# A change to a kernel

A Trainium2 kernel in Tile for eight cores. Each change is traced through the code before it is run; then its result is given, and at the end why.

## The inputs

From the reference program:

~~~python
kernel_name = 'mk_adj_resnorm_d2_adj_r2_b7542e'
~~~

The reference program's inputs, by name, type and shape, before any split over the cores:

~~~text
x: bfloat16 [8192, 128]
adj: bfloat16 [8192, 8192]
L0_gnn_weight: bfloat16 [128, 128]
L1_gnn_W_msg: bfloat16 [128, 128]
L1_gnn_b_msg: bfloat16 [128]
L1_gnn_W_ih: bfloat16 [384, 128]
L1_gnn_W_hh: bfloat16 [384, 128]
L1_gnn_b_ih: bfloat16 [384]
L1_gnn_b_hh: bfloat16 [384]
~~~

## The kernel

This version passes the check below.

~~~python
import concourse.bass as bass
import concourse.tile as tile
from concourse import mybir
from concourse.masks import make_identity
BF = mybir.dt.bfloat16
F32 = mybir.dt.float32
U32 = mybir.dt.uint32
ALU = mybir.AluOpType
ACTF = mybir.ActivationFunctionType
ENG = mybir.EngineType
N = 8192
NB = 8
P = 128
CA = 6
ORDER = [0, 4, 1, 5, 2, 6, 3, 7]
def input_shard_spec():
    return {
        "x": (("core_a", "core_b", "hbm"), None),
        "adj": (("core_a", "core_b", "hbm"), None),
    }
def kernel(tc, ins, outs):
    nc = tc.nc
    x, adj = ins["x"], ins["adj"]
    out = outs[0]
    groups = [list(range(8))]
    with (
        tc.tile_pool(name="big", bufs=1) as big,
        tc.tile_pool(name="cst", bufs=1) as cst,
        tc.tile_pool(name="sm", bufs=4) as sm,
    ):
        AT = big.tile([P, 32, 1024, 2], BF, name="AT")
        ATu = AT[:].rearrange("p a i e -> p a (i e)").bitcast(U32)
        DSP = [big.tile([P, 8, 2, P], BF, name=f"DSP{k}") for k in range(4)]
        X1 = [big.tile([P, 8, P], BF, name=f"X1_{b}") for b in range(NB)]
        def DS(b):
            k, e = divmod(b, 2)
            return DSP[k][:, :, e, :]
        with tc.collective(
            replica_groups=groups,
            shared_outs=[t[:] for t in DSP + X1],
            sems=21,
        ) as cc:
            stage_cm = tc.tile_pool(name="stage", bufs=5)
            stage = stage_cm.__enter__()
            stages = {}
            av = adj[:, :].rearrange(
                "(s k r e) (c z l) -> s k e z r c l", s=4, k=4, e=2, c=8, z=4
            )
            def load(b, s):
                k, e = divmod(b, 2)
                st = stage.tile([P, 2048], BF, name="st")
                for g in range(4):
                    nc.sync.dma_start(
                        out=st[32 * g : 32 * g + 32, :].rearrange("p (c l) -> p c l", c=8),
                        in_=av[s, k, e, g],
                    )
                stages[(b, s)] = st
            for s in range(4):
                load(0, s)
            xo = cst.tile([P, NB, P], BF, name="xo")
            for g in range(4):
                nc.scalar.dma_start(
                    out=xo[32 * g : 32 * g + 32, :, :].rearrange("p (k e) f -> p k (e f)", e=2),
                    in_=x[g * 256 : (g + 1) * 256, :].rearrange("(k q e) f -> q k (e f)", k=4, e=2),
                )
            w0 = cst.tile([P, P], BF, name="w0")
            nc.gpsimd.dma_start(out=w0[:], in_=ins["L0_gnn_weight"][:, :])
            ident = cst.tile([P, P], BF, name="ident")
            make_identity(nc, ident[:])
            ones = cst.tile([P, 1], BF, name="ones")
            nc.gpsimd.memset(ones[:], 1.0)
            mhalf = cst.tile([P, 1], F32, name="mhalf")
            nc.gpsimd.memset(mhalf[:], -0.5)
            epsl = cst.tile([P, 1], F32, name="epsl")
            nc.gpsimd.memset(epsl[:], 1e-5)
            epsd = cst.tile([P, 1], F32, name="epsd")
            nc.gpsimd.memset(epsd[:], 1e-6)
            zer = cst.tile([P, 512], BF, name="zer")
            nc.gpsimd.memset(zer[:], 0.0)
            sel = cst.tile([P, 4, P], F32, name="sel")
            nc.gpsimd.memset(sel[:], 0.0)
            wr = cst.tile([P, 7, P], BF, name="wr")
            nc.gpsimd.dma_start(out=wr[:, 0, :], in_=ins["L1_gnn_W_msg"][:, :])
            nc.gpsimd.dma_start(
                out=wr[:, 1:4, :], in_=ins["L1_gnn_W_ih"][:, :].rearrange("(t g) f -> g t f", t=3)
            )
            nc.gpsimd.dma_start(
                out=wr[:, 4:7, :], in_=ins["L1_gnn_W_hh"][:, :].rearrange("(t g) f -> g t f", t=3)
            )
            br = cst.tile([P, 7], BF, name="br")
            with nc.allow_non_contiguous_dma(reason="small bias vectors"):
                nc.gpsimd.dma_start(
                    out=br[:, 0:1], in_=ins["L1_gnn_b_msg"][:].rearrange("(g o) -> g o", o=1)
                )
                nc.gpsimd.dma_start(
                    out=br[:, 1:4], in_=ins["L1_gnn_b_ih"][:].rearrange("(t g) -> g t", t=3)
                )
                nc.gpsimd.dma_start(
                    out=br[:, 4:7], in_=ins["L1_gnn_b_hh"][:].rearrange("(t g) -> g t", t=3)
                )
            jj = cst.tile([P, 32], F32, name="jj")
            nc.vector.tensor_reduce(
                out=jj[:], in_=ident[:].rearrange("p (g r) -> p r g", g=4),
                axis=mybir.AxisListType.X, op=ALU.add,
            )
            for s in range(4):
                nc.vector.tensor_copy(out=sel[:, s, 32 * s : 32 * s + 32], in_=jj[:])
            wT = cst.tile([P, 7, P], BF, name="wT")
            S = cst.tile([P, NB, P], BF, name="S")
            dso = cst.tile([P, NB, P], BF, name="dso")
            dv = cst.tile([P, NB], F32, name="dv")
            x1o = cst.tile([P, NB, P], BF, name="x1o")
            pair = cst.tile([P, 2, NB, P], BF, name="pair")
            x1T, oo = pair[:, 0], pair[:, 1]
            junk = pair[:].rearrange("p t b f -> p (t b f)")[:, 0 : CA * 256]
            bias = cst.tile([P, 7], F32, name="bias")
            brz = cst.tile([P, 3], F32, name="brz")
            dummy = cst.tile([P, 1], F32, name="dummy")
            ov = out[:, :].rearrange("(c z k q e) f -> z k q c (e f)", c=8, z=4, k=4, e=2)
            with (
                tc.tile_pool(name="pp", bufs=1, space=bass.MemoryType.PSUM) as pp,
                tc.manual_schedule(engines={ENG.PE, ENG.DVE, ENG.Activation, ENG.Pool}),
            ):
                bk = [pp.tile([P, 512], F32, name=f"bk{i}") for i in range(8)]
                bb = [t[:].bitcast(BF).rearrange("p (b f) -> p b f", f=P) for t in bk]
                def acc(rb):
                    return bk[rb // 4][:, (rb % 4) * P : (rb % 4 + 1) * P]
                nc.scalar.activation(out=dummy[:], in_=epsl[:], func=ACTF.Sqrt)
                for h in range(2):
                    nc.tensor.matmul(
                        bk[h][:], lhsT=zer[:, 0:P], rhs=zer[:],
                        start=True, stop=False, skip_group_check=True,
                    )
                def support_in():
                    xT = stage.tile([P, NB, P], BF, name="xT", bufs=1)
                    for q in range(NB):
                        nc.tensor.transpose(bb[4][:, q, :], xo[:, q, :], ident[:])
                    nc.vector.tensor_copy(out=xT[:], in_=bb[4])
                    for q in range(NB):
                        nc.tensor.matmul(
                            bk[5 + q // 4][:, (q % 4) * P : (q % 4 + 1) * P],
                            lhsT=xT[:, q, :], rhs=w0[:],
                            start=(q % 4 == 0), stop=(q % 4 == 3), skip_group_check=True,
                        )
                def support_out():
                    for h, op in enumerate([nc.scalar.copy, nc.vector.tensor_copy]):
                        op(out=S[:, 4 * h : 4 * h + 4, :].rearrange("p b f -> p (b f)"), in_=bk[5 + h][:])
                def weights_in():
                    for w in range(7):
                        nc.tensor.transpose(bb[4][:, w, :], wr[:, w, :], ident[:])
                def weights_out():
                    nc.vector.tensor_copy(out=wT[:], in_=bb[4][:, 0:7, :])
                    nc.gpsimd.tensor_copy(out=bias[:], in_=br[:])
                    nc.gpsimd.tensor_tensor(
                        out=brz[:, 0:2], in0=bias[:, 1:3], in1=bias[:, 4:6], op=ALU.add
                    )
                    nc.gpsimd.tensor_scalar(
                        out=brz[:, 2:3], in0=brz[:, 1:2], scalar1=-1.0, scalar2=None, op0=ALU.mult
                    )
                def ATs(ck, e, b):
                    return AT[:, ck, b * P : (b + 1) * P, e]
                def mm(rb, jb):
                    k, e = divmod(jb, 2)
                    for R in range(8):
                        nc.tensor.matmul(
                            acc(rb), lhsT=ATs(R * 4 + k, e, rb), rhs=DS(jb)[:, R, :],
                            start=False, stop=(jb == NB - 1 and R == 7), skip_group_check=True,
                        )
                def loop(b):
                    nc.tensor.matmul(
                        acc(b), lhsT=ident[:], rhs=dso[:, b, :],
                        start=False, stop=False, skip_group_check=True,
                    )
                def scale(b):
                    last = b == NB - 1
                    dg = bk[2 + b % 2][:, b // 2 : b // 2 + 1]
                    dd = sm.tile([P, 1], F32, name="dd")
                    nc.scalar.activation(out=dd[:], in_=dg, func=ACTF.Identity, bias=epsd[:])
                    nc.gpsimd.tensor_tensor(out=dv[:, b : b + 1], in0=dd[:], in1=mhalf[:], op=ALU.pow)
                    eng = nc.vector if last else nc.gpsimd
                    eng.tensor_scalar(
                        out=dso[:, b, :], in0=S[:, b, :], scalar1=dv[:, b : b + 1], scalar2=None,
                        op0=ALU.mult,
                    )
                    cc.remote_dma_broadcast_einops(
                        DS(b), dso[:, b, :], remote_sem=cc.sems[b], repeat="R p f -> S p R f"
                    )
                    cc.wait_inc(cc.sems[b], 16, acquire=[DS(b)])
                for b in range(NB):
                    part = sm.tile([P, 4], F32, name="part")
                    for s in range(4):
                        if b:
                            load(b, s)
                        i0 = b * P + 32 * s
                        st = stages[(b, s)]
                        nc.vector.transpose(
                            out=ATu[:, :, i0 : i0 + 32],
                            in_=st[:].bitcast(U32).rearrange("p (a q) -> p a q", a=32),
                        )
                        nc.scalar.activation(
                            out=junk, in_=st[:, 0 : CA * 256], func=ACTF.Copy,
                            accum_out=part[:, s : s + 1],
                        )
                        if b == 0 and s == 1:
                            support_in()
                        if b == 0 and s == 2:
                            support_out()
                        if b == 1 and s == 1:
                            weights_out()
                        if b and s == 0:
                            scale(b - 1)
                    dg = bk[2 + b % 2][:, b // 2 : b // 2 + 1]
                    for s in range(4):
                        nc.tensor.matmul(
                            dg, lhsT=sel[:, s, :], rhs=part[:, s : s + 1],
                            start=(s == 0), stop=False, skip_group_check=True,
                        )
                    for t in range(8 * CA, 64):
                        nc.tensor.matmul(
                            dg, lhsT=ATs(t // 2, t % 2, b), rhs=ones[:],
                            start=False, stop=(t == 63), skip_group_check=True,
                        )
                    if b == 0:
                        weights_in()
                    else:
                        for jb in range(b - 1):
                            mm(b, jb)
                        for rb in range(b + 1):
                            mm(rb, b - 1)
                        loop(b - 1)
                scale(NB - 1)
                loop(NB - 1)
                def finish0(rb, mv, y, sd):
                    rs = sm.tile([P, 1], F32, name="rs")
                    nc.vector.reciprocal(out=rs[:], in_=sd[:])
                    nc.vector.tensor_scalar(
                        out=x1o[:, rb, :], in0=y[:], scalar1=mv[:, 0:1], scalar2=rs[:],
                        op0=ALU.subtract, op1=ALU.mult,
                    )
                    cc.remote_dma_broadcast_einops(
                        X1[rb][:], x1o[:, rb, :], remote_sem=cc.sems[8 + rb], repeat="R p f -> S p R f"
                    )
                    cc.wait_inc(cc.sems[8 + rb], 16, acquire=[X1[rb][:]])
                held = None
                for rb in ORDER:
                    mm(rb, NB - 1)
                    y = sm.tile([P, P], F32, name="y")
                    nc.vector.scalar_tensor_tensor(
                        out=y[:], in0=acc(rb), scalar=dv[:, rb : rb + 1],
                        in1=xo[:, rb, :], op0=ALU.mult, op1=ALU.add,
                    )
                    if held:
                        finish0(*held)
                    st6 = sm.tile([P, 6], F32, name="st6")
                    nc.vector.bn_stats(out=st6[:], in_=y[:])
                    mv = sm.tile([P, 2], F32, name="mv")
                    nc.vector.bn_aggr(out=mv[:], in_=st6[:])
                    sd = sm.tile([P, 1], F32, name="sd")
                    nc.scalar.activation(out=sd[:], in_=mv[:, 1:2], func=ACTF.Sqrt, bias=epsl[:])
                    held = (rb, mv, y, sd)
                finish0(*held)
                nc.scalar.activation(out=dummy[:], in_=epsl[:], func=ACTF.Sigmoid)
                stage_cm.__exit__(None, None, None)
                wk_cm = tc.tile_pool(name="wk", bufs=2)
                wk = wk_cm.__enter__()
                def flip(h):
                    for j in range(4):
                        nc.tensor.transpose(bb[6][:, 4 * h + j, :], x1o[:, 4 * h + j, :], ident[:])
                    nc.scalar.copy(out=x1T[:, 4 * h : 4 * h + 4, :], in_=bb[6][:, 4 * h : 4 * h + 4, :])
                pg = [bk[0], bk[1]]
                ph, pn, pm = bk[2], bk[3], bk[7]
                def hidden(b0, nb):
                    w = nb * P
                    xTc = x1T[:, b0 : b0 + nb, :].rearrange("p b f -> p (b f)")
                    for gi in range(2):
                        nc.tensor.matmul(
                            pg[gi][:, 0:w], lhsT=wT[:, 4 + gi, :], rhs=xTc,
                            start=True, stop=False, skip_group_check=True,
                        )
                    nc.tensor.matmul(ph[:, 0:w], lhsT=wT[:, 6, :], rhs=xTc, start=True, stop=True)
                def gru(b0, nb, ag, o, final):
                    w = nb * P
                    c = slice(o * P, o * P + w)
                    b0 = b0 + o
                    pys = [pm, bk[6]][o % 2]
                    xTc = x1T[:, b0 : b0 + nb, :].rearrange("p b f -> p (b f)")
                    agT = wk.tile([P, 512], BF, name="agT")
                    nc.vector.tensor_copy(out=agT[:, 0:w], in_=ag[:, c])
                    yield
                    nc.tensor.matmul(pys[:, 0:w], lhsT=wT[:, 0, :], rhs=agT[:, 0:w], start=True, stop=True)
                    ms = wk.tile([P, 512], BF, name="ms")
                    nc.scalar.activation(out=ms[:, 0:w], in_=pys[:, 0:w], func=ACTF.Relu, bias=bias[:, 0:1])
                    yield
                    for gi in range(2):
                        nc.tensor.matmul(
                            pg[gi][:, c], lhsT=wT[:, 1 + gi, :], rhs=ms[:, 0:w],
                            start=False, stop=True, skip_group_check=True,
                        )
                    nc.tensor.matmul(
                        pn[:, c], lhsT=wT[:, 3, :], rhs=ms[:, 0:w], start=True, stop=True,
                        skip_group_check=True,
                    )
                    gr = wk.tile([P, 512], BF, name="gr")
                    nc.scalar.activation(out=gr[:, 0:w], in_=pg[0][:, c], func=ACTF.Sigmoid, bias=brz[:, 0:1])
                    t1 = wk.tile([P, 512], F32, name="t1")
                    nc.vector.scalar_tensor_tensor(
                        out=t1[:, 0:w], in0=ph[:, c], scalar=bias[:, 6:7], in1=gr[:, 0:w],
                        op0=ALU.add, op1=ALU.mult,
                    )
                    nc.vector.tensor_tensor(out=t1[:, 0:w], in0=t1[:, 0:w], in1=pn[:, c], op=ALU.add)
                    yield
                    gz = wk.tile([P, 512], BF, name="gz")
                    nc.scalar.activation(out=gz[:, 0:w], in_=pg[1][:, c], func=ACTF.Sigmoid, bias=brz[:, 1:2])
                    nn = wk.tile([P, 512], BF, name="nn")
                    nc.scalar.activation(out=nn[:, 0:w], in_=t1[:, 0:w], func=ACTF.Tanh, bias=bias[:, 3:4])
                    xz = wk.tile([P, 512], BF, name="xz")
                    nc.vector.scalar_tensor_tensor(
                        out=xz[:, 0:w], in0=gz[:, 0:w], scalar=1.0, in1=xTc, op0=ALU.add, op1=ALU.mult,
                    )
                    oz = wk.tile([P, 512], BF, name="oz")
                    nc.vector.tensor_scalar(
                        out=oz[:, 0:w], in0=gz[:, 0:w], scalar1=-1.0, scalar2=1.0,
                        op0=ALU.mult, op1=ALU.add,
                    )
                    yield
                    u = wk.tile([P, 512], BF, name="u")
                    nc.vector.tensor_tensor(out=u[:, 0:w], in0=oz[:, 0:w], in1=nn[:, 0:w], op=ALU.mult)
                    if final and o:
                        nc.scalar.activation(out=dummy[:], in_=epsl[:], func=ACTF.Sqrt)
                    py = pys[:].rearrange("p (b f) -> p b f", f=P)
                    yield
                    for j in range(nb):
                        nc.tensor.matmul(
                            py[:, j, :], lhsT=xz[:, j * P : (j + 1) * P], rhs=ident[:],
                            start=(j == 0), stop=False, skip_group_check=True,
                        )
                    for j in range(nb):
                        nc.tensor.matmul(
                            py[:, j, :], lhsT=u[:, j * P : (j + 1) * P], rhs=ident[:],
                            start=False, stop=True, skip_group_check=True,
                        )
                    mv = sm.tile([P, 4, 2], F32, name="mv4")
                    sx = sm.tile([P, 4, 6], F32, name="sx")
                    for j in range(nb):
                        nc.vector.bn_stats(out=sx[:, j, :], in_=py[:, j, :])
                    for j in range(nb):
                        nc.vector.bn_aggr(out=mv[:, j, :], in_=sx[:, j, :])
                    ve = sm.tile([P, 4], F32, name="ve")
                    rs = sm.tile([P, 4], F32, name="rs4")
                    if final:
                        nc.scalar.activation(out=ve[:, 0:nb], in_=mv[:, 0:nb, 1], func=ACTF.Sqrt, bias=epsl[:])
                        yield
                        nc.vector.reciprocal(out=rs[:, 0:nb], in_=ve[:, 0:nb])
                    else:
                        nc.vector.tensor_scalar(
                            out=ve[:, 0:nb], in0=mv[:, 0:nb, 1], scalar1=1e-5, scalar2=None, op0=ALU.add
                        )
                        nc.gpsimd.tensor_tensor(
                            out=rs[:, 0:nb], in0=ve[:, 0:nb], in1=mhalf[:].to_broadcast([P, nb]), op=ALU.pow
                        )
                        yield
                    for j in range(nb):
                        nc.vector.tensor_scalar(
                            out=oo[:, b0 + j, :], in0=py[:, j, :], scalar1=mv[:, j, 0:1],
                            scalar2=rs[:, j : j + 1], op0=ALU.subtract, op1=ALU.mult,
                        )
                    if final:
                        cc.remote_dma_broadcast_einops(
                            DS(b0), oo[:, b0, :], remote_sem=cc.sems[12 + b0], repeat="R p f -> S p R f"
                        )
                        cc.wait_inc(cc.sems[12 + b0], 16, acquire=[DS(b0)])
                        if o:
                            store(b0 // 2, [nc.sync, nc.scalar])
                        return
                    for k in range(b0 // 2, (b0 + nb) // 2):
                        cc.remote_dma_broadcast_einops(
                            DSP[k][:].rearrange("p r e f -> p r (e f)"),
                            oo[:, 2 * k : 2 * k + 2, :].rearrange("p b f -> p (b f)"),
                            remote_sem=cc.sems[16 + k if k < 2 else 20], repeat="R p f -> S p R f",
                        )
                        cc.wait_inc(cc.sems[16 + k if k < 2 else 20], 16, acquire=[DSP[k][:]])
                        store(k, [nc.sync, nc.sync])
                def store(k, eng):
                    for g in range(4):
                        eng[g % 2].dma_start(
                            out=ov[g, k],
                            in_=DSP[k][32 * g : 32 * g + 32, :, :, :].rearrange("p r e f -> p r (e f)"),
                        )
                flip(0)
                run = None
                chunks = [(0, 4), (4, 2), (6, 2)]
                for ci, (b0, nb) in enumerate(chunks):
                    w = nb * P
                    ag = bk[4 + ci % 2]
                    for t, jb in enumerate(ORDER):
                        k, e = divmod(jb, 2)
                        for R in range(8):
                            nc.tensor.matmul(
                                ag[:, 0:w], lhsT=X1[jb][:, R, :],
                                rhs=AT[:, R * 4 + k, b0 * P : b0 * P + w, e],
                                start=(t == 0 and R == 0), stop=(t == NB - 1 and R == 7),
                                skip_group_check=True,
                            )
                        if ci == 0 and t == 3:
                            flip(1)
                        if run:
                            next(run, None)
                        if t == 6:
                            hidden(b0, nb)
                    if run:
                        for _ in run:
                            pass
                    run = gru(b0, nb, ag, 0, False) if ci < 2 else None
                runs = [gru(6, 1, ag, o, True) for o in range(2)]
                while runs:
                    runs = [r for r in runs if next(r, 0) is None]
                wk_cm.__exit__(None, None, None)
~~~

## The check

Each version is built for the chip and then run in the instruction-level simulator with its race detector on. The run must end, and the outputs must be finite and agree with the reference within bounds. A version can fail by a data race, a semaphore race, a deadlock, NaN or inf, wrong values, a read of memory that it has not written, or a refusal by the build. The simulator fills memory that was never written with NaN and refuses most reads of bytes that still belong to an earlier tile. Tile gives a tile its slot at its first write; tiles of one tag take their slots in the order in which the code first writes them, while other ready work may be reordered; a deadlock over slots is found when the kernel is built.

## Change 1, to the kernel above

~~~diff
--- before.py
+++ after.py
@@ -11,8 +11,8 @@
 N = 8192
 NB = 8
 P = 128
-CA = 6
-ORDER = [0, 4, 1, 5, 2, 6, 3, 7]
+CA = 5
+EARLY = [0, 0, 0, 3, 3, 3, 3, 0]
 def input_shard_spec():
     return {
         "x": (("core_a", "core_b", "hbm"), None),
@@ -75,9 +75,9 @@
             nc.gpsimd.memset(epsl[:], 1e-5)
             epsd = cst.tile([P, 1], F32, name="epsd")
             nc.gpsimd.memset(epsd[:], 1e-6)
-            zer = cst.tile([P, 512], BF, name="zer")
+            zer = cst.tile([P, 256], BF, name="zer")
             nc.gpsimd.memset(zer[:], 0.0)
-            sel = cst.tile([P, 4, P], F32, name="sel")
+            sel = cst.tile([P, 4, P], BF, name="sel")
             nc.gpsimd.memset(sel[:], 0.0)
             wr = cst.tile([P, 7, P], BF, name="wr")
             nc.gpsimd.dma_start(out=wr[:, 0, :], in_=ins["L1_gnn_W_msg"][:, :])
@@ -108,7 +108,9 @@
             wT = cst.tile([P, 7, P], BF, name="wT")
             S = cst.tile([P, NB, P], BF, name="S")
             dso = cst.tile([P, NB, P], BF, name="dso")
-            dv = cst.tile([P, NB], F32, name="dv")
+            own = cst.tile([P, NB, 2, P], BF, name="own")
+            sq = cst.tile([P, NB], F32, name="sq")
+            es = cst.tile([P, NB], F32, name="es")
             x1o = cst.tile([P, NB, P], BF, name="x1o")
             pair = cst.tile([P, 2, NB, P], BF, name="pair")
             x1T, oo = pair[:, 0], pair[:, 1]
@@ -124,11 +126,11 @@
                 bk = [pp.tile([P, 512], F32, name=f"bk{i}") for i in range(8)]
                 bb = [t[:].bitcast(BF).rearrange("p (b f) -> p b f", f=P) for t in bk]
                 def acc(rb):
-                    return bk[rb // 4][:, (rb % 4) * P : (rb % 4 + 1) * P]
+                    return bk[rb % 4][:, (rb // 4) * P : (rb // 4 + 1) * P]
                 nc.scalar.activation(out=dummy[:], in_=epsl[:], func=ACTF.Sqrt)
-                for h in range(2):
+                for h in range(4):
                     nc.tensor.matmul(
-                        bk[h][:], lhsT=zer[:, 0:P], rhs=zer[:],
+                        bk[h][:, 0:256], lhsT=zer[:, 0:P], rhs=zer[:],
                         start=True, stop=False, skip_group_check=True,
                     )
                 def support_in():
@@ -167,25 +169,34 @@
                             start=False, stop=(jb == NB - 1 and R == 7), skip_group_check=True,
                         )
                 def loop(b):
-                    nc.tensor.matmul(
-                        acc(b), lhsT=ident[:], rhs=dso[:, b, :],
-                        start=False, stop=False, skip_group_check=True,
-                    )
+                    for h in range(2):
+                        nc.tensor.matmul(
+                            acc(b), lhsT=ident[:], rhs=own[:, b, h, :],
+                            start=False, stop=False, skip_group_check=True,
+                        )
                 def scale(b):
-                    last = b == NB - 1
-                    dg = bk[2 + b % 2][:, b // 2 : b // 2 + 1]
-                    dd = sm.tile([P, 1], F32, name="dd")
-                    nc.scalar.activation(out=dd[:], in_=dg, func=ACTF.Identity, bias=epsd[:])
-                    nc.gpsimd.tensor_tensor(out=dv[:, b : b + 1], in0=dd[:], in1=mhalf[:], op=ALU.pow)
-                    eng = nc.vector if last else nc.gpsimd
+                    dg = bk[7 - b % 2][:, b // 2 : b // 2 + 1]
+                    nc.scalar.activation(out=sq[:, b : b + 1], in_=dg, func=ACTF.Sqrt, bias=epsd[:])
+                    eng = nc.vector if b == NB - 1 else nc.gpsimd
                     eng.tensor_scalar(
-                        out=dso[:, b, :], in0=S[:, b, :], scalar1=dv[:, b : b + 1], scalar2=None,
-                        op0=ALU.mult,
+                        out=dso[:, b, :], in0=S[:, b, :], scalar1=sq[:, b : b + 1], scalar2=None,
+                        op0=ALU.divide,
                     )
                     cc.remote_dma_broadcast_einops(
                         DS(b), dso[:, b, :], remote_sem=cc.sems[b], repeat="R p f -> S p R f"
                     )
                     cc.wait_inc(cc.sems[b], 16, acquire=[DS(b)])
+                    tt = sm.tile([P, P], F32, name="tt", bufs=2)
+                    eng.scalar_tensor_tensor(
+                        out=tt[:], in0=xo[:, b, :], scalar=sq[:, b : b + 1], in1=dso[:, b, :],
+                        op0=ALU.mult, op1=ALU.add,
+                    )
+                    eng.tensor_copy(out=own[:, b, 0, :], in_=tt[:])
+                    eng.tensor_tensor(out=own[:, b, 1, :], in0=tt[:], in1=own[:, b, 0, :], op=ALU.subtract)
+                    eng.scalar_tensor_tensor(
+                        out=es[:, b : b + 1], in0=sq[:, b : b + 1], scalar=1e-5, in1=sq[:, b : b + 1],
+                        op0=ALU.mult, op1=ALU.mult,
+                    )
                 for b in range(NB):
                     part = sm.tile([P, 4], F32, name="part")
                     for s in range(4):
@@ -207,34 +218,38 @@
                             support_out()
                         if b == 1 and s == 1:
                             weights_out()
-                        if b and s == 0:
-                            scale(b - 1)
-                    dg = bk[2 + b % 2][:, b // 2 : b // 2 + 1]
+                    ph2 = sm.tile([P, 2, 4], BF, name="ph2")
+                    nc.gpsimd.tensor_copy(out=ph2[:, 0, :], in_=part[:])
+                    nc.gpsimd.tensor_tensor(out=ph2[:, 1, :], in0=part[:], in1=ph2[:, 0, :], op=ALU.subtract)
+                    dg = bk[7 - b % 2][:, b // 2 : b // 2 + 1]
+                    for t in range(8 * CA, 64):
+                        nc.tensor.matmul(
+                            dg, lhsT=ATs(t // 2, t % 2, b), rhs=ones[:],
+                            start=(t == 8 * CA), stop=False, skip_group_check=True,
+                        )
                     for s in range(4):
-                        nc.tensor.matmul(
-                            dg, lhsT=sel[:, s, :], rhs=part[:, s : s + 1],
-                            start=(s == 0), stop=False, skip_group_check=True,
-                        )
-                    for t in range(8 * CA, 64):
-                        nc.tensor.matmul(
-                            dg, lhsT=ATs(t // 2, t % 2, b), rhs=ones[:],
-                            start=False, stop=(t == 63), skip_group_check=True,
-                        )
+                        for h in range(2):
+                            nc.tensor.matmul(
+                                dg, lhsT=sel[:, s, :], rhs=ph2[:, h, s : s + 1],
+                                start=False, stop=(s == 3 and h == 1), skip_group_check=True,
+                            )
+                    scale(b)
                     if b == 0:
                         weights_in()
                     else:
-                        for jb in range(b - 1):
+                        for rb in range(EARLY[b - 1], b):
+                            mm(rb, b - 1)
+                        for jb in range(b):
                             mm(b, jb)
-                        for rb in range(b + 1):
-                            mm(rb, b - 1)
                         loop(b - 1)
-                scale(NB - 1)
+                    for rb in range(EARLY[b]):
+                        mm(rb, b)
                 loop(NB - 1)
-                def finish0(rb, mv, y, sd):
+                def finish0(rb, mv, sd):
                     rs = sm.tile([P, 1], F32, name="rs")
                     nc.vector.reciprocal(out=rs[:], in_=sd[:])
                     nc.vector.tensor_scalar(
-                        out=x1o[:, rb, :], in0=y[:], scalar1=mv[:, 0:1], scalar2=rs[:],
+                        out=x1o[:, rb, :], in0=acc(rb), scalar1=mv[:, 0:1], scalar2=rs[:],
                         op0=ALU.subtract, op1=ALU.mult,
                     )
                     cc.remote_dma_broadcast_einops(
@@ -242,22 +257,17 @@
                     )
                     cc.wait_inc(cc.sems[8 + rb], 16, acquire=[X1[rb][:]])
                 held = None
-                for rb in ORDER:
+                for rb in range(NB):
                     mm(rb, NB - 1)
-                    y = sm.tile([P, P], F32, name="y")
-                    nc.vector.scalar_tensor_tensor(
-                        out=y[:], in0=acc(rb), scalar=dv[:, rb : rb + 1],
-                        in1=xo[:, rb, :], op0=ALU.mult, op1=ALU.add,
-                    )
+                    st6 = sm.tile([P, 6], F32, name="st6")
+                    nc.vector.bn_stats(out=st6[:], in_=acc(rb))
                     if held:
                         finish0(*held)
-                    st6 = sm.tile([P, 6], F32, name="st6")
-                    nc.vector.bn_stats(out=st6[:], in_=y[:])
                     mv = sm.tile([P, 2], F32, name="mv")
                     nc.vector.bn_aggr(out=mv[:], in_=st6[:])
                     sd = sm.tile([P, 1], F32, name="sd")
-                    nc.scalar.activation(out=sd[:], in_=mv[:, 1:2], func=ACTF.Sqrt, bias=epsl[:])
-                    held = (rb, mv, y, sd)
+                    nc.scalar.activation(out=sd[:], in_=mv[:, 1:2], func=ACTF.Sqrt, bias=es[:, rb : rb + 1])
+                    held = (rb, mv, sd)
                 finish0(*held)
                 nc.scalar.activation(out=dummy[:], in_=epsl[:], func=ACTF.Sigmoid)
                 stage_cm.__exit__(None, None, None)
@@ -386,13 +396,12 @@
                             out=ov[g, k],
                             in_=DSP[k][32 * g : 32 * g + 32, :, :, :].rearrange("p r e f -> p r (e f)"),
                         )
-                flip(0)
                 run = None
                 chunks = [(0, 4), (4, 2), (6, 2)]
                 for ci, (b0, nb) in enumerate(chunks):
                     w = nb * P
                     ag = bk[4 + ci % 2]
-                    for t, jb in enumerate(ORDER):
+                    for t, jb in enumerate(range(NB)):
                         k, e = divmod(jb, 2)
                         for R in range(8):
                             nc.tensor.matmul(
@@ -401,8 +410,8 @@
                                 start=(t == 0 and R == 0), stop=(t == NB - 1 and R == 7),
                                 skip_group_check=True,
                             )
-                        if ci == 0 and t == 3:
-                            flip(1)
+                        if ci == 0 and t in (2, 4):
+                            flip(t // 2 - 1)
                         if run:
                             next(run, None)
                         if t == 6:
~~~

### Trace

1. Hunks in order.
- `CA` goes from 6 to 5, and `EARLY` replaces `ORDER`.
- `zer` becomes [P,256] and `sel` becomes BF.
- `dv` goes; `own`, `sq` and `es` come.
- `acc(rb)` moves to bank rb%4, column block rb//4. The zeroing matmuls cover banks 0 to 3, columns 0:256.
- `loop` does two matmuls from `own`.
- `scale` uses bank 7-b%2, Sqrt and divide, and builds `tt`, `own`, `es`.
- The degree code gains `ph2`, puts the ones matmuls first, and calls `scale(b)` in trip b, before that trip's mm calls. The mm order changes.
- `finish0` and the stats read `acc(rb)` instead of `y`; the Sqrt bias is `es`.
- The tail loops use natural order, and the flips move to t=2 and t=4.

2. Names. `ORDER`, `dv`, `dd` and `y` have no remaining reader: both ORDER loops now use `range(NB)`, and `held` is `(rb, mv, sd)`, matching `finish0(rb, mv, sd)`. `mhalf` is still used in `gru`.

3. CA=5. `junk` is `pair` elements 0:1280, and ACT sums `st[:, 0:1280]`. One c block is 256 bf16, or 128 u32, or four of the 32 a-chunks, so five blocks are chunks 0..19. The ones matmuls run t=40..63, with t//2 = 20..31. The two sets partition all 32 chunks, so every column is counted once.

4. The degree group. `start=(t == 8 * CA)` is at t=40, the first matmul; the stop is at s=3,h=1, the last. `ph2` holds part in bf16 and the remainder `part - ph2[:, 0]`, both written by Pool before the matmuls read them. `sel` holds only 0 and 1, exact in bf16. The split keeps about 16 bits of the sum.

5. Does dg collide with other users of banks 6 and 7? dg(0) is bank 7 column 0. `support_in` writes banks 5 and 6 at b=0,s=1, and `support_out` reads them at s=2, before dg(1) takes bank 6. dg(2) starts in bank 7 and clears its bits, but group 0 is complete by then and the Trainium skill's PSUM page says `first_mm` clears bits, not data. dg(6) and dg(7) are read by `scale` before `flip` writes bank 6 and before `gru` writes bank 7. Tile orders same-bank accesses of two engines.

6. Accumulator bits. The zero matmuls write columns 0:256 of banks 0 to 3. acc(0) is bank 0, 0:128; acc(3) is bank 3, 0:128; acc(4) is bank 0, 128:256; acc(7) is bank 3, 128:256. All eight lie in the zeroed columns, so every later `start=False` adds. No dg start touches banks 0 to 3 any longer.

7. Is each (rb, jb) done exactly once?
- b=1: mm(0,0), mm(1,0).
- b=2: mm(0,1), mm(1,1), mm(2,0), mm(2,1).
- b=3: mm(0..2,2), mm(3,0..2), then early mm(0..2,3).
- b=4: range(3,4) gives mm(3,3), then mm(4,0..3), then early mm(0..2,4).
- b=7: range(3,7) gives mm(3..6,6), then mm(7,0..6), and `EARLY[7]` is 0.
- The final loop gives mm(0..7,7).

No pair is missing or doubled, and early rb stays at most 2, below b, so its AT block exists. The loops add blocks 0..6 in trips 1..7 and block 7 after.

8. Could the earlier `scale(b)` deadlock? Its ACT Sqrt waits for dg(b). That waits for the trip-b transposes, parts and `ph2`, all earlier on their queues. PE's early mm(0..2,3) waits for DS(3) from all cores, and each core sends it after its own dg(3), which is ahead of that wait. Loads for trip b+1 need slots whose readers belong to earlier tiles (five `st` slots). No cycle forms, whichever queue carries `wait_inc`.

9. Algebra. Before, y = acc·d^-1/2 + x. Now acc' = acc + x·sq, which is y·sq. Its variance is d times larger, and `es` = sq·1e-5·sq = 1e-5·d, so the normalised result is the same. `dso` = S/sq is the old product. `own` h=0 and h=1 are the high and low bf16 parts of `tt` = x·sq + dso, and the identity matmuls add both.

10. Operand rules. The Pool operands in the changed code (`S`, `sq`, `xo`, `dso`, `tt`, `own`, `es`, `part`, `ph2`) are in SBUF; dg is read by ACT. `bn_stats` and `tensor_scalar` on DVE take one PSUM input. Pool with divide and `scalar_tensor_tensor` is new: the Trainium skill does not list either as forbidden, nor state them as supported, so that stays a residual risk. It is not a shown fault.

11. SBUF bytes per partition.
- AT 131072, DSP 16384, X1 16384: 163840.
- Stage 5×4096 + 2048 = 22528.
- cst: xo 2048, w0 256, ident 256, zer 512, sel 1024, wr 1792, jj 128, wT 1792, S 2048, dso 2048, own 4096, x1o 2048, pair 4096 = 22144, plus ten small tiles (ones, mhalf, epsl, epsd, br, sq, es, bias, brz, dummy) at 32 = 320.
- sm: tt 1024, sx 384, nine small tags at 4×32 = 1152: 2560.

The total is 211392. The Trainium skill's SBUF page gives about 208 KiB usable, leaving about 1,400. `wk` takes 2×10240 = 20480 after the stage is released, less than 22528.

12. Tail reads. At rb=4, mm(4,7) writes bank 0 while DVE may still hold `finish0(0)` there; Tile's bank tracking orders them, and `finish0(0)` was queued at rb=1. `mv` and `sd` are held one trip with four slots.

13. Flips. flip(0) at t=2 precedes `hidden(0,4)` at t=6; flip(1) at t=4 precedes `hidden(4,2)` in the next chunk. All `x1o` writes are queued before either, and their inputs come from PE work already issued. `hidden` overwrites banks 0 to 2 after the last `finish0` reads, by the same tracking.

14. Reuse of DSP by peers' output broadcasts. An output needs X1[7] from every core, and `finish0(7)` follows mm(7,7), the last mm on PE, where the Trainium skill says matmuls complete in program order. So no peer still reads DS.

15. Weighing: no fault was found. The riskiest new access is `acc(rb)` read in place while its bank-mate accumulates; the per-bank ordering and the zeroing of `bk[h][:, 0:256]` close it. The residue is the builder's view of the new Pool operations and the margin of about 1,400 bytes. The forecast is a pass.

Verdict before the run: it passes the check (chance of passing: 76 in 100).

### Result

The version was refused by the build.

~~~text
AssertionError: tensor_scalar on nc.gpsimd: op0=divide and op1=bypass must each be one of bypass, add, subtract, mult, max, min, is_equal, is_gt, is_ge, is_le, is_lt, the Pool engine's TENSOR_SCALAR op set (neuron-cc: NCC_IXCG966 "Instruction engine check failed (Pool)"; a bit-vector op pair is a Vector-engine-only form there, NCC_IBIR766). not_equal and the bit-vector ops run on nc.vector.tensor_scalar; divide, pow, mod and abs_max on neither engine's tensor_scalar
~~~

## Trying a fix

The message refuses `tensor_scalar` on `nc.gpsimd` with `op0=divide`; its `op1=bypass` is allowed. The change put `op0=ALU.divide` into `scale`, where `eng` is Pool for blocks 0 to 6, in place of a multiply by `dv`. Step 10 of the trace left Pool's divide as an open risk, which the build now decides. The message bars divide from either engine's `tensor_scalar`, so block 7 on `nc.vector` has the same fault and moving engines cannot help. The repair must supply 1/`sq` and multiply by it. The passing kernel already ran `ALU.pow` through Pool's `tensor_tensor`, so `sq` to the power -1 into a new `rq` uses that form and adds no work to the DVE queue. `sq` itself stays for `tt` and `es`. No other printed `tensor_scalar` divides.

~~~diff
--- before.py
+++ after.py
@@ -76,4 +76,6 @@
             epsd = cst.tile([P, 1], F32, name="epsd")
             nc.gpsimd.memset(epsd[:], 1e-6)
+            mone = cst.tile([P, 1], F32, name="mone")
+            nc.gpsimd.memset(mone[:], -1.0)
             zer = cst.tile([P, 256], BF, name="zer")
             nc.gpsimd.memset(zer[:], 0.0)
@@ -112,4 +114,5 @@
             sq = cst.tile([P, NB], F32, name="sq")
             es = cst.tile([P, NB], F32, name="es")
+            rq = cst.tile([P, NB], F32, name="rq")
             x1o = cst.tile([P, NB, P], BF, name="x1o")
             pair = cst.tile([P, 2, NB, P], BF, name="pair")
@@ -178,8 +181,11 @@
                     dg = bk[7 - b % 2][:, b // 2 : b // 2 + 1]
                     nc.scalar.activation(out=sq[:, b : b + 1], in_=dg, func=ACTF.Sqrt, bias=epsd[:])
+                    nc.gpsimd.tensor_tensor(
+                        out=rq[:, b : b + 1], in0=sq[:, b : b + 1], in1=mone[:], op=ALU.pow
+                    )
                     eng = nc.vector if b == NB - 1 else nc.gpsimd
                     eng.tensor_scalar(
-                        out=dso[:, b, :], in0=S[:, b, :], scalar1=sq[:, b : b + 1], scalar2=None,
-                        op0=ALU.divide,
+                        out=dso[:, b, :], in0=S[:, b, :], scalar1=rq[:, b : b + 1], scalar2=None,
+                        op0=ALU.mult,
                     )
                     cc.remote_dma_broadcast_einops(
~~~

The multiply is in the printed op set, and pow in `tensor_tensor` on Pool passed before. `mone` and `rq` add 64 bytes per partition, so the trace's total becomes 211456 of about 208 KiB. No new wait cycle arises, since `rq` waits only for `sq`. The main remaining risk is that the refusal hid a second one: `scalar_tensor_tensor` on Pool, for `tt` and `es`, has no passing precedent in this kernel. Chance of passing: 52 in 100.

The patched version was refused by the build.

~~~text
ValueError: I-282: Engine Pool is invalid for TensorScalarPtr instruction. Must be DVE. A scalar_tensor_tensor runs only on the Vector engine (DVE), and the compiler refuses the program. Use nc.vector.scalar_tensor_tensor
~~~

### A second try, on top of the first

The first try's cause stood and its patch closed it: the divide refusal is gone, and another fault that it hid now shows. Message I-282 says a `scalar_tensor_tensor`, issued as TensorScalarPtr, must run on DVE, but its engine here is Pool. In `scale`, `eng` is `nc.gpsimd` for blocks 0 to 6, and the change added two such calls, for `tt` and for `es`; both are illegal there. The other such calls already name `nc.vector`. The repair must supply `xo`·`sq` + `dso` and `sq`·`sq`·1e-5 in forms Pool takes. Each splits into one `tensor_scalar` multiply and one `tensor_tensor`, both of which the passing kernel ran on Pool. Moving them to `nc.vector` would also satisfy the message, but would put every block's self-loop work on the queue that the transposes use.

~~~diff
--- before.py
+++ after.py
@@ -194,13 +194,17 @@
                     cc.wait_inc(cc.sems[b], 16, acquire=[DS(b)])
                     tt = sm.tile([P, P], F32, name="tt", bufs=2)
-                    eng.scalar_tensor_tensor(
-                        out=tt[:], in0=xo[:, b, :], scalar=sq[:, b : b + 1], in1=dso[:, b, :],
-                        op0=ALU.mult, op1=ALU.add,
-                    )
+                    eng.tensor_scalar(
+                        out=tt[:], in0=xo[:, b, :], scalar1=sq[:, b : b + 1], scalar2=None,
+                        op0=ALU.mult,
+                    )
+                    eng.tensor_tensor(out=tt[:], in0=tt[:], in1=dso[:, b, :], op=ALU.add)
                     eng.tensor_copy(out=own[:, b, 0, :], in_=tt[:])
                     eng.tensor_tensor(out=own[:, b, 1, :], in0=tt[:], in1=own[:, b, 0, :], op=ALU.subtract)
-                    eng.scalar_tensor_tensor(
-                        out=es[:, b : b + 1], in0=sq[:, b : b + 1], scalar=1e-5, in1=sq[:, b : b + 1],
-                        op0=ALU.mult, op1=ALU.mult,
+                    eng.tensor_tensor(
+                        out=es[:, b : b + 1], in0=sq[:, b : b + 1], in1=sq[:, b : b + 1], op=ALU.mult
+                    )
+                    eng.tensor_scalar(
+                        out=es[:, b : b + 1], in0=es[:, b : b + 1], scalar1=1e-5, scalar2=None,
+                        op0=ALU.mult,
                     )
                 for b in range(NB):
~~~

No `scalar_tensor_tensor` is left on Pool, and the new calls use only multiply and add in forms with a precedent there. The in-place steps read and write the same elements, with `tt` and `es` in fp32, so the values stay as meant and no space is added. What remains is what a build refusal could still hide: the estimated SBUF margin of about 1,400 bytes, and the first run of the new accumulation order in the simulator. Chance of passing: 80 in 100.

The patched version passed the check.

The run confirms that no refusal remains and that the whole patched version passes; it was not run on a chip. The patch cures both faults: no divide and no Pool `scalar_tensor_tensor` is left, while `tt` and `es` keep their meaning. It gives up single instructions for pairs and adds the tiles `mone` and `rq`. `nc.vector.reciprocal`, as in `finish0`, is another way to form 1/`sq`; these tries did not run it.

## Why change 1 failed

Two rules of the build decide the case, and both come from its messages. `tensor_scalar` takes no divide, on Pool or on Vector, so the call for b=7 would be refused too (not run alone). `scalar_tensor_tensor` runs on Vector only, so the calls for b=0 to 6 are illegal whatever ALU operations they name.

Before the change, Pool's `tensor_tensor` with `ALU.pow` formed the inverse root, the `tensor_scalar` in `scale` only multiplied, and each `scalar_tensor_tensor` named `nc.vector`.

On a chip. The build refuses this version, so no program exists and nothing reaches a chip.

The trace in hindsight. Step 10 went wrong. It reached the place, "Pool with divide and `scalar_tensor_tensor` is new", and then let it go as "a residual risk. It is not a shown fault". Both halves of that risk were faults. The step left the two forms open and the forecast still went to a pass, and it did not ask the same about the Vector divide at b=7.

The printed code held a warning for each. Divide appears nowhere in the passing kernel: it raises to -0.5 by `tensor_tensor` with a `mhalf` tile, and in `finish0` it divides by `reciprocal` and a multiply. Its `scalar_tensor_tensor` calls are all on `nc.vector`, while Pool gets only plainer forms. These lines advise caution but prove no rule; the rules themselves came from the build.

Step 15 then named `acc(rb)` as the riskiest access, and kept the Pool operations only as residue. The deciding steps for what the refusals hid are 7, 8, 9 and 11, and they hold: the patched version keeps their order and algebra, and its 64 added bytes fit in the roughly 1,400 spare.

To carry over. When a change puts a new ALU operation or a new instruction form on an engine, check both the form and the operation against what each engine the call can select accepts: `tensor_scalar` takes divide and pow on neither Pool nor Vector, though `tensor_tensor` on Pool accepted pow here, and `scalar_tensor_tensor` runs only on Vector.
